# A change to a kernel

A Trainium2 kernel in raw Bass. Each change is traced through the code before it is run; then its result is given, and at the end why.

## The inputs

From the reference program:

~~~python
kernel_name = 'mk_sandwich_d1_jaxref_r4_5d108b'
~~~

The reference program's inputs, by name, type and shape:

~~~text
L0_attn_x: float32 [8, 2048, 256]
L0_attn_time_decay: float32 [256]
L0_attn_time_first: float32 [256]
L0_attn_time_mix_k: float32 [1, 1, 256]
L0_attn_time_mix_v: float32 [1, 1, 256]
L0_attn_time_mix_r: float32 [1, 1, 256]
L0_attn_Wk: float32 [256, 256]
L0_attn_Wv: float32 [256, 256]
L0_attn_Wr: float32 [256, 256]
L0_attn_Wo: float32 [256, 256]
L0_ffn_router_w: float32 [256, 8]
L0_ffn_w1: float32 [8, 256, 256]
L0_ffn_w2: float32 [8, 256, 256]
L0_ffn_shared_gate_up: float32 [256, 512]
L0_ffn_shared_down: float32 [256, 256]
L0_ffn_shared_gate_w: float32 [256, 1]
~~~

## The kernel

This version passes the check below. Parts that the changes do not touch are left out, as marked.

~~~python
from contextlib import ExitStack
import concourse.bass as bass
from concourse import mybir
ALU = mybir.AluOpType
ACT = mybir.ActivationFunctionType
AX_X = mybir.AxisListType.X
F32 = mybir.dt.float32
F32R = mybir.dt.float32r
BF16 = mybir.dt.bfloat16
U32 = mybir.dt.uint32
I32 = mybir.dt.int32
P = 128
TC = 512
NT = TC // P
EPS = 1e-5
# ... lines 16 to 22 stand in the diff
    E = w1.shape[0]
    H = D // P
    N = B * T
    NCH = N // TC
    assert D == 256 and E == 8 and T == CARRY * TC
    RW = E + 2
    CAP = N + BLK
    NB = 2 * N // BLK + E - 1
    NBP = NB + 1
    NJ = N // BLK
    x_v = x.rearrange("b (c j p) d -> (b c) p j d", j=NT, p=P)
    out_v = out.rearrange("b (c j p) d -> (b c) p j d", j=NT, p=P)
# ... lines 35 to 41 stand in the diff
        def sem(name):
            return ctx.enter_context(nc.semaphore(name))
        weh = sb("weh", [P, E * 1024], F32R)
        wel = sb("wel", [P, E * 1024], F32R)
        wqh = sb("wqh", [P, 3, 2, H, D], F32R)
        wql = sb("wql", [P, 3, 2, H, D], F32R)
        woh = sb("woh", [P, H, D], F32R)
        wol = sb("wol", [P, H, D], F32R)
        wgh = sb("wgh", [P, H, 2 * D], F32R)
        wgl = sb("wgl", [P, H, 2 * D], F32R)
        wdh = sb("wdh", [P, H, D], F32R)
        wdl = sb("wdl", [P, H, D], F32R)
# ... lines 54 to 56 left out
        hTh = sb("hTh", [P, H, TC + 1], F32R)
        hTl = sb("hTl", [P, H, TC + 1], F32R)
        h2h = sb("h2h", [P, H, TC], F32R)
        h2l = sb("h2l", [P, H, TC], F32R)
        rkh = sb("rkh", [P, H, TC], F32R)
        rkl = sb("rkl", [P, H, TC], F32R)
# ... lines 63 to 72 left out
        ee = sb("ee", [P, H, TC])
        st = sb("st", [P, 3, H, TC + 1])
        x1 = sb("x1", [P, NT, D])
        h2n = sb("h2n", [P, NT, XW])
        ysh = sb("ysh", [P, NT, D])
# ... lines 78 to 94 left out
        nb = sb("nb", [P, 4, NT])
        cst = sb("cst", [P, NCH, NT])
        csum = sb("csum", [P, 2, NT])
        lg = sb("lg", [P, NT, RW])
        top = sb("top", [P, NT, 8])
        idx = sb("idx", [P, NT, 8], U32)
# ... lines 101 to 103 left out
        ssum = sb("ssum", [P, NT])
        mm = sb("mm", [P, 2, NT, E])
        m12 = sb("m12", [P, NT, E], BF16)
        pm = sb("pm", [P, 2, NT, E])
        cwt = sb("cwt", [P, NT, E])
        pos = sb("pos", [P, NT, E])
# ... lines 110 to 118 stand in the diff
        wstep = sb("wstep", [P, E])
        ones8 = sb("ones8", [P, E])
        tabx = sb("tabx", [P, NBP], I32)
        tabe = sb("tabe", [P, NBP], I32)
        tabp = sb("tabp", [P, NBP], I32)
        tail = sb("tail", [P, E], I32)
        ioti = sb("ioti", [P, NBP], I32)
        iotb = sb("iotb", [P, NBP])
        iot2 = sb("iot2", [P, NBP])
        tbf = sb("tbf", [P, 2, NBP])
        PS = [ctx.enter_context(nc.psum_tensor(f"PS{i}", [P, TC], F32)) for i in range(8)]
        pA, pB, pC, pD = PS[0:2], PS[2:4], PS[4:6], PS[6:8]
# ... lines 131 to 138 left out
        s_const = sem("s_const")
        s_vec = sem("s_vec")
        s_prep = sem("s_prep")
# ... lines 142 to 153 left out
        s_nb = [sem(f"s_nb{n}") for n in range(4)]
# ... lines 155 to 191 left out
        s_ro = sem("s_ro")
# ... lines 193 to 200 left out
        s_shl = sem("s_shl")
        s_dn = sem("s_dn")
        s_ys = sem("s_ys")
        s_st1 = sem("s_st1")
        s_st2 = sem("s_st2")
# ... lines 206 to 216 stand in the diff
        s_xl = sem("s_xl")
        s_hid = sem("s_hid")
        s_sil = sem("s_sil")
        s_Th = sem("s_Th")
        s_ah = sem("s_ah")
        s_al2 = sem("s_al2")
        s_yp = sem("s_yp")
# ... lines 224 to 239 stand in the diff
            return flat(t).rearrange("p (j d) -> p j d", j=NT)
        hf = nx[:, :, :].rearrange("p j d -> p (j d)").rearrange("p (a t) -> p a t", a=H)
        xb = [flat(t)[:, 0:2 * XW].rearrange("p (j d) -> p j d", j=2) for t in (kk, vv, tr, dl)]
        sil = [flat(t)[:, 0:2 * D].rearrange("p (j d) -> p j d", j=2) for t in (al, be)]
        yb = [t[:, 0:2, :] for t in (xin, nx, x1)]
        xTh = [hTh[:, 0, 0:TC], rkh[:, 0, :]]
        xTl = [hTl[:, 0, 0:TC], rkl[:, 0, :]]
        aTh = [h2h[:, 0, :], shh[:, 0, :]]
        aTl = [h2l[:, 0, :], shl[:, 0, :]]
# ... lines 249 to 254 stand in the diff
        @block.sync
        def _(sp):
            with nc.allow_non_contiguous_dma(reason="small vectors, once"):
                for i, v in enumerate((mix_k, mix_v, mix_r)):
                    sp.dma_start(vec[:, i, :], v.rearrange("o t (a p) -> p (o t a)", p=P)).then_inc(s_vec, 16)
                for i, v in enumerate((u_in, decay)):
                    sp.dma_start(vec[:, 3 + i, :], v.rearrange("(a p) -> p a", p=P)).then_inc(s_vec, 16)
                sp.wait_ge(s_const, NCONST)
                sp.dma_start(rwf[:, :, 0:E], src_mat(router)).then_inc(s_vec, 16)
                sp.dma_start(rwf[:, :, E:E + 1], src_mat(gate_w)).then_inc(s_vec, 16)
            for m, parts in enumerate(loads):
                if m >= 4:
                    sp.wait_ge(s_wl, m - 3)
                for i, src in enumerate(parts):
                    w = src.shape[2]
                    dst = flat(stage[m % 4])[:, i * H * w:(i + 1) * H * w]
                    sp.dma_start(dst.rearrange("p (a n) -> p a n", a=H), src).then_inc(s_wld[m % 4], 16)
                if m == 3:
                    sp.dma_start(xin[:, :, :], x_v[0]).then_inc(s_x, 16)
            for i in range(FIRST, LAST + 1):
                if 0 <= i + 2 < NCH:
                    sp.wait_ge(s_nx, n(i + 1, NT, NT))
                    sp.dma_start(xin[:, :, :], x_v[i + 2]).then_inc(s_x, 16)
                if 0 <= i - 2 < NCH:
                    sp.wait_ge(s_ys, n(i - 2, NT, NT))
                    sp.dma_start(d_ys[i - 2], ysh[:, :, :].rearrange("p j d -> p (j d)")).then_inc(s_st2, 16)
                if 0 <= i - 1 < NCH:
                    sp.wait_ge(s_x1, n(i - 1, NT, NT))
                    sp.dma_start(d_x1[i - 1], x1[:, :, :].rearrange("p j d -> p (j d)")).then_inc(s_st1, 16)
                if 0 <= i < NCH:
                    if i:
                        sp.wait_ge(s_st1, 16 * i)
                        sp.wait_ge(s_h2, n(i - 1, NT, NT))
                    else:
                        sp.wait_ge(s_wl, NP)
                    sp.dma_start(x1[:, :, :], x_v[i]).then_inc(s_xr, 16)
            sp.wait_ge(s_zt, 1)
            sp.wait_ge(s_tab, 4)
            zt = h2n[:, 0:2, :]
            for e in range(E):
                r = sp.value_load(tail[0:1, e:e + 1], min_val=0, max_val=E * CAP - BLK)
                sp.dma_start(d_xd[bass.ds(r, BLK), :].rearrange("(p j) d -> p j d", p=P), zt).then_inc(s_tail, 16)
            sp.dma_start(d_xd[E * CAP:E * CAP + BLK, :].rearrange("(p j) d -> p j d", p=P), zt).then_inc(s_tail, 16)
            sp.wait_ge(s_tail, 16 * (E + 1))
# ... lines 299 to 318 stand in the diff
                if c < NCH:
# ... lines 320 to 325 stand in the diff
                    sp.wait_ge(s_res, n(m, NT, NT))
                    sp.dma_start(out_v[m], oC[m % 3][:, :, :]).then_inc(s_out[m % 3], 16)
            for i in range(3):
                sp.wait_ge(s_out[i], 16 * ((NCH - i + 2) // 3))
        @block.gpsimd
        def _(pool):
            g = nc.gpsimd
            g.memset(ident[:, :], 0.0).then_inc(s_const, 1)
            g.memset(lowf[:, :], 1.0).then_inc(s_const, 1)
            pool.wait_ge(s_const, 2)
            g.affine_select(out=ident[:, :], in_=ident[:, :], compare_op=ALU.not_equal, fill=1.0,
                            base=0, pattern=[[-1, P]], channel_multiplier=1).then_inc(s_const, 1)
            g.affine_select(out=lowf[:, :], in_=lowf[:, :], compare_op=ALU.is_gt, fill=0.0,
                            base=0, pattern=[[1, P]], channel_multiplier=-1).then_inc(s_const, 1)
            g.memset(rwf[:, :, :], 0.0).then_inc(s_const, 1)
            g.memset(mhalf[:, :], -0.5).then_inc(s_const, 1)
            g.memset(zero[:, :], 0.0).then_inc(s_const, 1)
# ... lines 343 to 348 stand in the diff
            for e in range(E):
                last = g.memset(iotac[:, e:e + 1], float(e * CAP))
            last.then_inc(s_const, 1)
            for e in range(E):
                last = g.memset(tb[:, e:e + 1], float(e * CAP))
            last.then_inc(s_const, 1)
            pool.wait_ge(s_const, NCONST)
            def norm_scale(w, c):
                pool.wait_ge(s_mv[w], n(c, NT, NT))
                g.tensor_scalar(var[:, w, :], mv[:, w, :, 1], EPS, None, ALU.add).then_inc(s_va[w], 1)
                g.tensor_scalar(nmn[:, w, :], mv[:, w, :, 0], -1.0, None, ALU.mult).then_inc(s_va[w], 1)
                pool.wait_ge(s_va[w], n(c, 2, 2))
                g.tensor_tensor(rstd[:, w, :], var[:, w, :], mhalf[:, :], ALU.pow).then_inc(s_rs[w], 1)
                pool.wait_ge(s_rs[w], c + 1)
                to = cst[:, c, :] if w == 1 else nb[:, w, :]
                g.tensor_tensor(to, nmn[:, w, :], rstd[:, w, :], ALU.mult).then_inc(s_nb[w], 1)
            for i in range(FIRST - 1, LAST + 1):
                m = i - 1
                if 0 <= m < NCH:
                    if m:
                        pool.wait_ge(s_x1, n(m - 1, NT, NT))
                    norm_scale(1, m)
                    if m:
                        pool.wait_ge(s_h2, n(m - 1, NT, NT))
                    norm_scale(2, m)
                    pool.wait_ge(s_h2, n(m, NT, NT))
                    pool.wait_ge(s_ro, n(m, NRO, R_CW))
                    for s in range(2):
                        for j in range(NT):
                            k = s * NT + j
                            g.indirect_dma_start(d_xd, bass.IndirectOffsetOnAxis(ap=ixs[:, k:k + 1], axis=0),
                                                 h2n[:, j, :], None).then_inc(s_sct, 16)
                if 0 <= i + 2 < NCH:
                    if i + 2:
                        pool.wait_ge(s_nx, n(i + 1, NT, NT))
                    norm_scale(0, i + 2)
# ... lines 385 to 415 stand in the diff
            copy = A.copy
            def all_of(t):
                return t[:, :, :].rearrange("p a n -> p (a n)")
            A.preload_act_table_set("natural_log_exp_and_others")
            act.wait_ge(s_vec, 16 * 7)
            A.activation(posw[:, :], vec[:, 4, :], ACT.Exp).then_inc(s_aprep, 1)
            copy(rwh[:, :, :], rwf[:, :, :]).then_inc(s_aprep, 1)
            act.wait_ge(s_const, NCONST)
            copy(lowb[:, :], lowf[:, :]).then_inc(s_aprep, 1)
            for i, t in enumerate((al, be, ee)):
                act.wait_ge(s_tmp, 4 * (i + 1))
                copy(wqh[:, i, :, :, :].rearrange("p s a n -> p (s a n)"), flat(t)).then_inc(s_wh, 1)
            act.wait_ge(s_tmp, 13)
            copy(all_of(woh), x1[:, 0:2, :].rearrange("p j d -> p (j d)")).then_inc(s_wh, 1)
            act.wait_ge(s_wld[2], 16)
            copy(all_of(wgh), flat(tr)).then_inc(s_wh, 1)
            act.wait_ge(s_wld[3], 16)
            copy(all_of(wdh), flat(dl)[:, 0:H * D]).then_inc(s_wh, 1)
            for e in range(E):
# ... lines 435 to 441 stand in the diff
                    act.wait_ge(s_sc, n(i - 1, 4, 4))
                for a in range(H):
                    act.wait_ge(s_pk, n(i, 2, a + 1))
                    copy(kk[:, a, :], pA[a][:, :]).then_inc(s_k, 1)
            def v_out(i):
                if i:
                    act.wait_ge(s_ev, i)
                for a in range(H):
                    act.wait_ge(s_pv, n(i, 2, a + 1))
                    copy(vv[:, a, :], pD[a][:, :]).then_inc(s_v, 1)
            def x_normed(c):
                act.wait_ge(s_x, 16 * (c + 1))
                act.wait_ge(s_nb[0], c + 1)
# ... lines 455 to 458 left out
                for j in range(NT):
                    A.activation(nx[:, j, :], xin[:, j, :], ACT.Identity, bias=nb[:, 0, j:j + 1],
                                 scale=rstd[:, 0, j:j + 1]).then_inc(s_nx, 1)
            def shared_out(m):
                act.wait_ge(s_ro, n(m, NRO, R_SG))
# ... lines 464 to 486 left out
            def turned_high(c):
                if c:
                    act.wait_ge(s_pr, n(c - 1, 2, 2))
                if c % CARRY == 0:
                    copy(hTh[:, :, 0], zero[:, :]).then_inc(s_hh, 1)
                else:
                    copy(hTh[:, :, 0], hTh[:, :, TC].bitcast(F32)).then_inc(s_hh, 1)
                act.wait_ge(s_hh, n(c, 3, 1))
                for a in range(H):
                    act.wait_ge(s_T1, n(c, 2, a + 1))
                    copy(hTh[:, a, 1:TC + 1], pB[a][:, :]).then_inc(s_hh, 1)
            def h2_normed(m):
# ... lines 499 to 502 left out
                act.wait_ge(s_nb[2], m + 1)
# ... lines 504 to 506 left out
            def h2_high(m):
# ... lines 508 to 510 left out
                for a in range(H):
                    act.wait_ge(s_T2, n(m, 2, a + 1))
                    copy(h2h[:, a, :], pC[a][:, :]).then_inc(s_h2h, 1)
# ... lines 514 to 525 left out
            def gate_weight(m):
                act.wait_ge(s_ro, n(m, NRO, R_EX))
                A.activation(sgt[:, :], lg[:, :, E], ACT.Tanh, scale=0.5).then_inc(s_sg, 1)
            def routed_exps(m):
                act.wait_ge(s_ro, n(m, NRO, R_EX))
# ... lines 531 to 536 left out
            def shared_high(m):
# ... lines 538 to 540 left out
                copy(shh[:, :, :], hf).then_inc(s_shh, 1)
            def rw_high(i):
# ... lines 543 to 545 left out
                copy(rkh[:, :, :], ee[:, :, :]).then_inc(s_rkh, 1)
# ... lines 547 to 578 left out
            for t in range(NB + 2):
                if t < NB:
                    act.wait_ge(s_Tx, t + 1)
                    if t >= 2:
                        act.wait_ge(s_hid, t - 1)
                    copy(xTh[t % 2], PS[t % 2][:, :]).then_inc(s_xh, 1)
                u = t - 1
                if 0 <= u < NB:
                    act.wait_ge(s_hid, u + 1)
# ... lines 588 to 597 stand in the diff
                if c >= 3:
                    act.wait_ge(s_out[c % 3], 16 * (c // 3))
                for j in range(NT):
                    A.activation(oC[c % 3][:, j, :], accC[c % 3][:, j, :], ACT.Identity,
                                 bias=csum[:, c % 2, j:j + 1]).then_inc(s_res, 1)
        @block.vector
        def _(dve):
            V = nc.vector
            dve.wait_ge(s_vec, 16 * 7)
            dve.wait_ge(s_aprep, 2)
            V.tensor_scalar(negw[:, :], posw[:, :], -1.0, None, ALU.mult).then_inc(s_prep, 1)
            V.tensor_scalar(omm[:, :, :], vec[:, 0:3, :], -1.0, 1.0, ALU.mult, ALU.add).then_inc(s_prep, 1)
# ... lines 610 to 616 stand in the diff
                src = flat(stage[i // 2])[:, (i % 2) * H * D:(i % 2 + 1) * H * D]
                for s in range(2):
                    for a in range(H):
                        m = vec[:, i, a:a + 1] if s == 0 else omm[:, i, a:a + 1]
                        V.tensor_scalar(flat(temp[i])[:, (s * H + a) * D:(s * H + a + 1) * D],
                                        src[:, a * D:(a + 1) * D], m, None, ALU.mult).then_inc(s_tmp, 1)
            V.tensor_scalar(x1[:, 0:2, :].rearrange("p j d -> p (j d)"), flat(vv)[:, H * D:2 * H * D], -0.5, None,
                            ALU.mult).then_inc(s_tmp, 1)
            dve.wait_ge(s_tmp, 13)
            for i in range(3):
                dve.wait_ge(s_wh, i + 1)
                V.tensor_tensor(wql[:, i, :, :, :].rearrange("p s a n -> p (s a n)"), flat(temp[i]),
                                wqh[:, i, :, :, :].rearrange("p s a n -> p (s a n)").bitcast(F32), ALU.subtract
                                ).then_inc(*((s_wl, 1) if i == 1 else (s_mats, 1)))
            def low_part(lo, src, hi):
                V.tensor_tensor(lo, src, hi.bitcast(F32), ALU.subtract).then_inc(s_wl, 1)
# ... lines 633 to 645 left out
            def stats(w, c, tile):
# ... lines 647 to 650 left out
                if c:
                    dve.wait_ge(s_nb[w], c)
# ... lines 653 to 660 left out
            def running_max(i):
                if i % CARRY == 0:
                    V.memset(st[:, 0, :, 0:1], -1e30).then_inc(s_cy, 1)
                    V.memset(st[:, 1:3, :, 0:1], 0.0).then_inc(s_cy, 1)
                else:
                    V.tensor_copy(st[:, 0, :, 0:1], st[:, 0, :, TC:TC + 1]).then_inc(s_cy, 1)
                    V.tensor_copy(st[:, 1:3, :, 0:1], st[:, 1:3, :, TC:TC + 1]).then_inc(s_cy, 1)
                dve.wait_ge(s_cy, n(i, 2, 2))
                for a in range(H):
                    dve.wait_ge(s_k, n(i, 2, a + 1))
                    V.tensor_tensor_scan(st[:, 0, a, 1:TC + 1], negw[:, a:a + 1].to_broadcast([P, TC]),
                                         kk[:, a, :], st[:, 0, a, 0:1], ALU.add, ALU.max).then_inc(s_pm, 1)
                dve.wait_ge(s_pm, n(i, 2, 2))
                V.tensor_tensor(dl[:, :, :], kk[:, :, :], st[:, 0, :, 0:TC], ALU.subtract).then_inc(s_dl, 1)
# ... lines 675 to 677 left out
            def residual(m):
                dve.wait_ge(s_xr, 16 * (m + 1))
                dve.wait_ge(s_rs[1], m + 1)
                for j in range(NT):
                    V.scalar_tensor_tensor(out=x1[:, j, :], in0=o_tile(j), scalar=rstd[:, 1, j:j + 1],
                                           in1=x1[:, j, :], op0=ALU.mult, op1=ALU.add).then_inc(s_x1, 1)
# ... lines 684 to 686 left out
            def scans(i):
                dve.wait_ge(s_be, i + 1)
                dve.wait_ge(s_v, n(i, 2, 2))
                V.tensor_tensor(kk[:, :, :], be[:, :, :], vv[:, :, :], ALU.mult).then_inc(s_bv, 1)
                dve.wait_ge(s_al, i + 1)
                for a in range(H):
                    V.tensor_tensor_scan(st[:, 1, a, 1:TC + 1], al[:, a, :], be[:, a, :], st[:, 1, a, 0:1],
                                         ALU.mult, ALU.add).then_inc(s_sc, 1)
                dve.wait_ge(s_bv, i + 1)
                for a in range(H):
                    V.tensor_tensor_scan(st[:, 2, a, 1:TC + 1], al[:, a, :], kk[:, a, :], st[:, 2, a, 0:1],
                                         ALU.mult, ALU.add).then_inc(s_sc, 1)
            def quotient(i):
                dve.wait_ge(s_E, n(i, 2, 2))
                if i % CARRY == 0:
                    V.memset(ee[:, :, 0:1], 1.0).then_inc(s_e0, 1)
                    dve.wait_ge(s_e0, i // CARRY + 1)
                dve.wait_ge(s_sc, n(i, 4, 4))
                V.scalar_tensor_tensor(out=al[:, :, :], in0=ee[:, :, :], scalar=EBOUND, in1=st[:, 1, :, 0:TC],
                                       op0=ALU.min, op1=ALU.add).then_inc(s_den, 1)
                V.scalar_tensor_tensor(out=dl[:, :, :], in0=ee[:, :, :], scalar=EBOUND, in1=vv[:, :, :],
                                       op0=ALU.min, op1=ALU.mult).then_inc(s_ev, 1)
                dve.wait_ge(s_ev, i + 1)
                V.tensor_tensor(dl[:, :, :], dl[:, :, :], st[:, 2, :, 0:TC], ALU.add).then_inc(s_num, 1)
            def turned_low(c):
# ... lines 712 to 715 left out
                else:
                    V.tensor_copy(hTl[:, :, 0], hTl[:, :, TC].bitcast(F32)).then_inc(s_hl, 1)
                dve.wait_ge(s_hl, n(c, 3, 1))
                for a in range(H):
                    dve.wait_ge(s_hh, n(c, 3, a + 2))
                    V.tensor_tensor(hTl[:, a, 1:TC + 1], pB[a][:, :], hTh[:, a, 1:TC + 1].bitcast(F32),
                                    ALU.subtract).then_inc(s_hl, 1)
# ... lines 723 to 727 left out
            def route(m):
# ... lines 729 to 731 left out
                V.tensor_copy(lg[:, :, :], pD[0][:, 0:NT * RW].rearrange("p (j e) -> p j e", j=NT)).then_inc(s_ro, 1)
                dve.wait_ge(s_ro, n(m, NRO, R_LG))
                for j in range(NT):
                    last = V.max(top[:, j, :], lg[:, j, 0:E])
                last.then_inc(s_ro, 1)
                dve.wait_ge(s_ro, n(m, NRO, R_TOP))
                V.tensor_tensor(ex[:, :, :], lg[:, :, 0:E], top[:, :, 0:1].to_broadcast([P, NT, E]), ALU.subtract
                                ).then_inc(s_ro, 1)
                for j in range(NT):
                    last = V.max_index(idx[:, j, :], top[:, j, :], lg[:, j, 0:E])
                last.then_inc(s_ro, 1)
                dve.wait_ge(s_ro, n(m, NRO, R_IDX))
                V.tensor_copy(idf[:, :, :], idx[:, :, :]).then_inc(s_ro, 1)
                dve.wait_ge(s_ro, n(m, NRO, R_IDF))
                experts = iota8[:, :].unsqueeze(1).to_broadcast([P, NT, E])
                V.tensor_tensor(mm[:, 0, :, :], experts, idf[:, :, 0:1].to_broadcast([P, NT, E]), ALU.is_equal)
                V.tensor_tensor(mm[:, 1, :, :], experts, idf[:, :, 1:2].to_broadcast([P, NT, E]), ALU.is_equal
                                ).then_inc(s_ro, 1)
                dve.wait_ge(s_ro, n(m, NRO, R_MM))
                V.tensor_tensor(m12[:, :, :], mm[:, 0, :, :], mm[:, 1, :, :], ALU.add).then_inc(s_ro, 1)
            def place(m):
                dve.wait_ge(s_rk, m + 1)
                V.tensor_tensor(pos[:, :, :], pD[1][:, 0:NT * E].rearrange("p (j e) -> p j e", j=NT),
                                tb[:, :].unsqueeze(1).to_broadcast([P, NT, E]), ALU.add).then_inc(s_ro, 1)
                dve.wait_ge(s_ro, n(m, NRO, R_POS))
                V.tensor_tensor(tb[:, :], tb[:, :], pD[1][:, NT * E:(NT + 1) * E], ALU.add).then_inc(s_ro, 1)
# ... lines 758 to 769 stand in the diff
                dve.wait_ge(s_ro, n(m, NRO, R_SUM))
# ... lines 771 to 777 stand in the diff
            def receptance(i):
                dve.wait_ge(s_num, i + 1)
                dve.wait_ge(s_tr, n(i, 2, 2))
                V.scalar_tensor_tensor(out=dl[:, :, :], in0=tr[:, :, :], scalar=1.0, in1=dl[:, :, :],
                                       op0=ALU.add, op1=ALU.mult).then_inc(s_q, 1)
                dve.wait_ge(s_r0, i + 1)
                V.tensor_tensor(al[:, :, :], al[:, :, :], be[:, :, :], ALU.mult).then_inc(s_nw, 1)
                dve.wait_ge(s_nw, n(i, 2, 1))
                V.scalar_tensor_tensor(out=al[:, :, :], in0=al[:, :, :], scalar=2.0, in1=be[:, :, :],
                                       op0=ALU.subtract, op1=ALU.mult).then_inc(s_nw, 1)
                dve.wait_ge(s_nw, n(i, 2, 2))
                dve.wait_ge(s_q, i + 1)
                V.tensor_tensor(ee[:, :, :], al[:, :, :], dl[:, :, :], ALU.mult).then_inc(s_rw, 1)
            def receptance_low(i):
# ... lines 792 to 794 left out
                V.tensor_tensor(rkl[:, :, :], ee[:, :, :], rkh[:, :, :].bitcast(F32), ALU.subtract).then_inc(s_rkl, 1)
            def shared(m):
                for f in range(H):
                    dve.wait_ge(s_hs, n(m, 2, f + 1))
                    dve.wait_ge(s_up, n(m, 2, f + 1))
                    V.tensor_tensor(hf[:, f, :], hf[:, f, :], pB[f][:, :], ALU.mult).then_inc(s_mul, 1)
# ... lines 801 to 835 left out
            def step(k):
                dve.wait_ge(s_tb, k)
            dve.wait_ge(s_ro, NCH * NRO)
            V.tensor_tensor(cnt[:, :], tb[:, :], iotac[:, :], ALU.subtract).then_inc(s_tb, 1)
            V.tensor_copy(tail[:, :], tb[:, :]).then_inc(s_tab, 1)
            V.tensor_scalar(iot2[:, :], iotb[:, :], float(BLK), None, ALU.mult).then_inc(s_tb, 1)
            step(2)
            V.tensor_tensor(big[:, :, 0:NJ], cnt[:, :].unsqueeze(2).to_broadcast([P, E, NJ]),
                            iot2[:, 0:NJ].unsqueeze(1).to_broadcast([P, E, NJ]), ALU.is_gt).then_inc(s_tb, 1)
            step(3)
            V.tensor_reduce(nbk[:, :], big[:, :, 0:NJ], AX_X, ALU.add).then_inc(s_tb, 1)
            step(4)
            V.tensor_tensor_scan(cum[:, :], ones8[:, :], nbk[:, :], zero[:, 0:1], ALU.mult, ALU.add).then_inc(s_tb, 1)
            V.tensor_scalar(wstep[:, :], nbk[:, :], -float(BLK), float(CAP), ALU.mult, ALU.add).then_inc(s_tb, 1)
            step(6)
            V.tensor_tensor(big[:, :, :], iotb[:, :].unsqueeze(1).to_broadcast([P, E, NBP]),
                            cum[:, :].unsqueeze(2).to_broadcast([P, E, NBP]), ALU.is_ge).then_inc(s_tb, 1)
            step(7)
            V.tensor_reduce(tbf[:, 0, :], big[:, :, :].rearrange("p e b -> p b e"), AX_X, ALU.add).then_inc(s_tb, 1)
            step(8)
            V.tensor_tensor(big[:, :, :], big[:, :, :], wstep[:, :].unsqueeze(2).to_broadcast([P, E, NBP]), ALU.mult
                            ).then_inc(s_tb, 1)
            step(9)
            V.tensor_reduce(tbf[:, 1, :], big[:, :, :].rearrange("p e b -> p b e"), AX_X, ALU.add).then_inc(s_tb, 1)
            step(10)
            V.tensor_tensor(tbf[:, 1, :], tbf[:, 1, :], iot2[:, :], ALU.add).then_inc(s_tb, 1)
            step(11)
# ... lines 863 to 903 stand in the diff
                for j in range(NT):
                    V.scalar_tensor_tensor(out=accC[c % 3][:, j, :], in0=accC[c % 3][:, j, :],
                                           scalar=rstd[:, 3, j:j + 1], in1=xC[c % 3][:, j, :],
# ... lines 907 to 913 stand in the diff
        @block.tensor
        def _(pe):
            mm_ = nc.tensor.matmul
            def transposes(src, bank, done):
# ... lines 918 to 929 left out
            def down(m):
                pe.wait_ge(s_shh, m + 1)
                pe.wait_ge(s_shl, n(m, 2, 2))
                for j in range(NT):
                    ins = product(pB[j // 2][:, (j % 2) * D:(j % 2 + 1) * D],
# ... lines 935 to 963 left out
            def values(i):
                if i >= 2:
                    pe.wait_ge(s_ro, n(i - 2, NRO, R_TB))
# ... lines 967 to 995 left out
            def gate_product(m):
                pe.wait_ge(s_tr, n(min(m + 1, NCH - 1), 2, 2))
                gate_up_product(m, 0, pA, s_gt)
            def up_product(m):
                if m + 2 < NCH:
# ... lines 1001 to 1003 left out
            def ranks(m):
                pe.wait_ge(s_ro, n(m, NRO, R_M12))
                if m + 1 < NCH:
                    pe.wait_ge(s_v, n(m + 1, 2, 2))
                lot = m12[:, :, :].rearrange("p j e -> p (j e)")
                mm_(pD[1][:, 0:NT * E], lowb[:, :], lot, start=True, stop=False)
                for j in range(NT - 1):
                    for k in range(j + 1, NT):
                        mm_(pD[1][:, k * E:(k + 1) * E], oneb[:, :], m12[:, j, :], start=False, stop=False)
                for j in range(NT):
                    ins = mm_(pD[1][:, NT * E:(NT + 1) * E], oneb[:, :], m12[:, j, :], start=False,
# ... lines 1015 to 1021 stand in the diff
                own, nxt, prv, old = 0 <= i < NCH, 0 <= i + 1 < NCH, 0 <= i - 1 < NCH, 0 <= i - 2 < NCH
                if old:
                    down(i - 2)
                if prv:
# ... lines 1026 to 1032 left out
                if prv:
                    T2(i - 1)
                    router_product(i - 1)
                    gate_product(i - 1)
                    up_product(i - 1)
                    ranks(i - 1)
                if nxt:
                    keys(i + 1)
            pe.wait_ge(s_tab, 4)
            pe.wait_ge(s_ys, n(NCH - 1, NT, NT))
            def block_in(t):
                pe.wait_ge(s_xb[t % 4], 16 * (t // 4 + 1))
                if t >= 2:
                    pe.wait_ge(s_xl, t - 1)
                for a in range(H):
                    for j in range(2):
                        ins = nc.tensor.transpose(PS[t % 2][:, a * D + j * P:a * D + (j + 1) * P],
                                                  xb[t % 4][:, j, a * P:(a + 1) * P], ident[:, :])
                ins.then_inc(s_Tx, 1)
            def expert(lh, ll, to, base):
                for j in range(2):
                    todo = []
                    for a in range(H):
                        at = slice(a * D + j * P, a * D + (j + 1) * P)
                        cols = bass.ds(base + a * D, D)
                        todo += [(lh[:, at], weh[:, cols]), (lh[:, at], wel[:, cols]), (ll[:, at], weh[:, cols])]
                    for k, (l, r) in enumerate(todo):
                        ins = mm_(to[:, j * D:(j + 1) * D], l, r, start=(k == 0), stop=(k == len(todo) - 1))
# ... lines 1061 to 1067 left out
            def block_turn(u):
                pe.wait_ge(s_sil, u + 1)
                if u >= 2:
                    pe.wait_ge(s_al2, u - 1)
                for f in range(2):
                    for j in range(2):
                        ins = nc.tensor.transpose(pC[u % 2][:, f * D + j * P:f * D + (j + 1) * P],
                                                  sil[u % 2][:, j, f * P:(f + 1) * P], ident[:, :])
                ins.then_inc(s_Th, 1)
            def block_out(w, e):
                pe.wait_ge(s_ah, w + 1)
                pe.wait_ge(s_al2, w + 1)
# ... lines 1080 to 1096 stand in the diff
_FFN = ["L0_ffn_router_w", "L0_ffn_w1", "L0_ffn_w2", "L0_ffn_shared_gate_up", "L0_ffn_shared_down",
        "L0_ffn_shared_gate_w"]
def kernel(**inputs):
    import numpy as _np
    import concourse.bacc as _bacc
# ... lines 1102 to 1105 left out
    for name in ["L0_attn_x"] + _VECTORS + _TURNED + _FFN:
# ... lines 1107 to 1109 left out
        args.append(nc.dram_tensor(f"in_{name}", a.shape, _mybir.dt.from_np(a.dtype), kind="ExternalInput").ap())
    shape = arrays["in_L0_attn_x"].shape
    out = nc.dram_tensor("out", shape, _mybir.dt.float32, kind="ExternalOutput").ap()
# ... lines 1113 to 1115 left out
~~~

## The check

Each version is built for the chip and then run in the instruction-level simulator with its race detector on. The run must end, and the outputs must be finite and agree with the reference within bounds. A version can fail by a data race, a semaphore race, a deadlock, NaN or inf, wrong values, a read of memory that it has not written, or a refusal by the build. The simulator fills memory that was never written with NaN and refuses most reads of bytes that still belong to an earlier tile. The race detector takes semaphore waits and drains, with what follows from them, as order. Queue order serves between TensorE's matmuls and transposes, except in the row-tile case below; on another engine it does not order a compute instruction's write after an earlier compute instruction's read, whatever the distance. It also counts as data races, when nothing orders them, two engines on one PSUM bank and 32-partition quadrant, reads included; two matmuls from different row tiles of one tiling mode into one bank and quadrant; and two Pool instructions in which different Q7 cores both read or both write the same 16 partitions, the cores being counted from each operand's start partition. A wait on an engine's compute instruction covers its earlier compute instructions. Most reads of SBUF or PSUM bytes last written under another tensor's name are refused, padding included.

## Change 1, to the kernel above

~~~diff
--- before.py
+++ after.py
@@ -16,7 +16,7 @@
 EBOUND = 2.0 ** 57
 CARRY = 4
 BLK = 256
-XW = 264
+XW = 272
 def rwkv_moe(nc, x, decay, u_in, mix_k, mix_v, mix_r, wkT, wvT, wrT, woT, router, w1, w2,
              gate_up, down, gate_w, out):
     B, T, D = x.shape
@@ -35,7 +35,7 @@
     d_x1 = nc.dram_tensor("d_x1", [NCH, P, NT * D], F32).ap()
     d_ys = nc.dram_tensor("d_ys", [NCH, P, NT * D], F32).ap()
     d_xd = nc.dram_tensor("d_xd", [E * CAP + BLK, XW], F32).ap()
-    d_y = nc.dram_tensor("d_y", [NB * BLK, D], F32).ap()
+    d_y = nc.dram_tensor("d_y", [2 * N + 1, D], F32).ap()
     with ExitStack() as ctx:
         def sb(name, shape, dt=F32):
             return ctx.enter_context(nc.sbuf_tensor(name, shape, dt))
@@ -110,9 +110,13 @@
         tb = sb("tb", [P, E])
         sgt = sb("sgt", [P, NT])
         sgw = sb("sgw", [P, 2, NT])
-        posa = sb("posa", [P, NCH, 2 * NT])
+        posa = sb("posa", [P, 2 * NT])
         ixs = sb("ixs", [P, 2 * NT], U32)
-        ixc = sb("ixc", [P, NCH * 2 * NT], U32)
+        toki = sb("toki", [P, NT], I32)
+        tok = sb("tok", [P, NT])
+        mt = sb("mt", [P, NT, E])
+        cwb = sb("cwb", [P, 8, 2])
+        ixb = sb("ixb", [P, 8, 2], U32)
         cnt = sb("cnt", [P, E])
         nbk = sb("nbk", [P, E])
         cum = sb("cum", [P, E])
@@ -206,11 +210,11 @@
         s_sct = sem("s_sct")
         s_zt = sem("s_zt")
         s_tb = sem("s_tb")
-        s_ix = sem("s_ix")
+        s_tok = sem("s_tok")
         s_tab = sem("s_tab")
-        s_ixc = sem("s_ixc")
         s_tail = sem("s_tail")
         s_xb = [sem(f"s_xb{i}") for i in range(4)]
+        s_tl = sem("s_tl")
         s_yo = [sem(f"s_yo{i}") for i in range(3)]
         s_Tx = sem("s_Tx")
         s_xh = sem("s_xh")
@@ -224,16 +228,17 @@
         s_y = sem("s_y")
         s_ca = [sem(f"s_ca{i}") for i in range(3)]
         s_cx = [sem(f"s_cx{i}") for i in range(3)]
-        s_g0 = [sem(f"s_g0{i}") for i in range(3)]
-        s_g1 = [sem(f"s_g1{i}") for i in range(3)]
+        s_c0 = [sem(f"s_c0{i}") for i in range(2)]
+        s_c1 = [sem(f"s_c1{i}") for i in range(2)]
+        s_sum = sem("s_sum")
         s_cc = sem("s_cc")
         s_fin = sem("s_fin")
         s_res = sem("s_res")
         s_out = [sem(f"s_out{i}") for i in range(3)]
-        (R_LG, R_TOP, R_EX, R_IDX, R_IDF, R_MM, R_M12, R_POS, R_TB, R_PM, R_POSA, R_IX, R_SUM, R_CWT, R_CW,
-         R_SG) = range(1, 17)
-        NRO = 16
-        NCONST = 13
+        (R_LG, R_TOP, R_EX, R_IDX, R_IDF, R_MM, R_M12, R_POS, R_TB, R_PM, R_POSA, R_IX, R_MT, R_DST, R_SUM, R_CWT,
+         R_CW, R_SG) = range(1, 19)
+        NRO = 18
+        NCONST = 14
         def n(c, per, k):
             return c * per + k
         def rows(t):
@@ -249,6 +254,10 @@
         accC = [rows(t) for t in (kk, vv, tr)]
         xC = [rows(t) for t in (dl, al, be)]
         oC = [xin, nx, x1]
+        stf = st[:, :, :, :].rearrange("p k a t -> p (k a t)")
+        y0C = [rows(ee), ysh[:, :, :]]
+        y1C = [stf[:, i * TC * H:(i + 1) * TC * H].rearrange("p (j d) -> p j d", j=NT) for i in range(2)]
+        y_v = d_y[1:2 * N + 1, :].rearrange("(s c j p) d -> s c p j d", s=2, j=NT, p=P)
         big = st[:, :, :, :].rearrange("p k a t -> p (k a t)")[:, 0:E * NBP].rearrange("p (e b) -> p e b", e=E)
         FIRST, LAST = -1, NCH + 1
         block = ctx.enter_context(nc.Block())
@@ -299,20 +308,14 @@
             def load_block(b):
                 if b >= 4:
                     sp.wait_ge(s_Tx, b - 3)
-                    sp.wait_ge(s_y, 2 * (b - 3))
+                    sp.wait_ge(s_tl, 2 * (b - 3))
                 r = sp.value_load(tabx[0:1, b:b + 1], min_val=0, max_val=E * CAP)
                 sp.dma_start(xb[b % 4], d_xd[bass.ds(r, BLK), :].rearrange("(p j) d -> p j d", p=P)
                              ).then_inc(s_xb[b % 4], 16)
-            for b in range(4):
+            for b in range(NB):
                 load_block(b)
-            for b in range(NB):
-                sp.wait_ge(s_y, 2 * (b + 1))
-                sp.dma_start(d_y[b * BLK:(b + 1) * BLK, :].rearrange("(p j) d -> p j d", p=P), yb[b % 3]
-                             ).then_inc(s_yo[b % 3], 16)
-                if b + 4 < NB:
-                    load_block(b + 4)
             for i in range(3):
-                sp.wait_ge(s_yo[i], 16 * ((NB - i + 2) // 3))
+                sp.wait_ge(s_yo[i], 32 * ((NB - i + 2) // 3))
             sp.wait_ge(s_st1, 16 * NCH)
             sp.wait_ge(s_st2, 16 * NCH)
             for c in range(NCH + 2):
@@ -320,6 +323,10 @@
                     if c >= 3:
                         sp.wait_ge(s_res, n(c - 3, NT, NT))
                     sp.dma_start(accC[c % 3], d_ys[c].rearrange("p (j d) -> p j d", j=NT)).then_inc(s_ca[c % 3], 16)
+                    if c >= 2:
+                        sp.wait_ge(s_sum, 2 * (c - 1))
+                    sp.dma_start(y0C[c % 2], y_v[0, c]).then_inc(s_c0[c % 2], 16)
+                    sp.dma_start(y1C[c % 2], y_v[1, c]).then_inc(s_c1[c % 2], 16)
                     sp.dma_start(xC[c % 3], d_x1[c].rearrange("p (j d) -> p j d", j=NT)).then_inc(s_cx[c % 3], 16)
                 if c >= 2:
                     m = c - 2
@@ -343,6 +350,7 @@
             g.memset(oneb[:, :], 1.0).then_inc(s_const, 1)
             g.memset(ones8[:, :], 1.0).then_inc(s_const, 1)
             g.iota(ioti[:, :], [[1, NBP]], base=0, channel_multiplier=0).then_inc(s_const, 1)
+            g.iota(toki[:, :], [[P, NT]], base=1, channel_multiplier=1).then_inc(s_const, 1)
             for e in range(E):
                 last = g.memset(iota8[:, e:e + 1], float(e))
             last.then_inc(s_const, 1)
@@ -385,31 +393,20 @@
             pool.wait_ge(s_sct, 16 * 2 * NT * NCH)
             pool.wait_ge(s_T2, n(NCH - 1, 2, 2))
             g.memset(h2n[:, 0:2, :], 0.0).then_inc(s_zt, 1)
-            pool.wait_ge(s_ixc, 1)
-            for i in range(3):
-                pool.wait_ge(s_yo[i], 16 * ((NB - i + 2) // 3))
-            def gather(c, s):
-                for j in range(NT):
-                    k = c * 2 * NT + s * NT + j
-                    g.indirect_dma_start(accC[c % 3][:, j, :], None, d_y,
-                                         bass.IndirectOffsetOnAxis(ap=ixc[:, k:k + 1], axis=0),
-                                         compute_op=ALU.add).then_inc((s_g0, s_g1)[s][c % 3], 16)
-            for c in range(NCH + 2):
-                if c < NCH:
-                    pool.wait_ge(s_ca[c % 3], 16 * (c // 3 + 1))
-                    gather(c, 0)
-                if 1 <= c <= NCH:
-                    pool.wait_ge(s_g0[(c - 1) % 3], 16 * NT * ((c - 1) // 3 + 1))
-                    gather(c - 1, 1)
-                if c >= 2:
-                    m = c - 2
-                    if m:
-                        pool.wait_ge(s_fin, n(m - 1, NT, NT))
-                    norm_scale(3, m)
-                    pool.wait_ge(s_nb[3], m + 1)
-                    if m >= 2:
-                        pool.wait_ge(s_res, n(m - 2, NT, NT))
-                    g.tensor_tensor(csum[:, m % 2, :], nb[:, 3, :], cst[:, m, :], ALU.add).then_inc(s_cc, 1)
+            for w in range(NB):
+                pool.wait_ge(s_tl, 2 * (w + 1))
+                pool.wait_ge(s_y, 2 * (w + 1))
+                for j in range(2):
+                    g.indirect_dma_start(d_y, bass.IndirectOffsetOnAxis(ap=ixb[:, w % 8, j:j + 1], axis=0),
+                                         yb[w % 3][:, j, :], None).then_inc(s_yo[w % 3], 16)
+            for m in range(NCH):
+                if m:
+                    pool.wait_ge(s_fin, n(m - 1, NT, NT))
+                norm_scale(3, m)
+                pool.wait_ge(s_nb[3], m + 1)
+                if m >= 2:
+                    pool.wait_ge(s_res, n(m - 2, NT, NT))
+                g.tensor_tensor(csum[:, m % 2, :], nb[:, 3, :], cst[:, m, :], ALU.add).then_inc(s_cc, 1)
         @block.scalar
         def _(act):
             A = nc.scalar
@@ -435,7 +432,7 @@
                 m = 4 + e
                 act.wait_ge(s_wld[m % 4], 16 * ((2, 2, 1, 1)[m % 4] + 2 * (m // 4)))
                 copy(weh[:, e * 1024:(e + 1) * 1024], flat(stage[m % 4])).then_inc(s_wh, 1)
-            act.wait_ge(s_prep, 4)
+            act.wait_ge(s_prep, 5)
             act.wait_ge(s_wl, NP)
             def k_out(i):
                 if i:
@@ -588,10 +585,12 @@
                     if u >= 2:
                         act.wait_ge(s_Th, u - 1)
                     A.activation(sil[u % 2].rearrange("p j d -> p (j d)"), pB[u % 2][:, :], ACT.Silu).then_inc(s_sil, 1)
-                    act.wait_ge(s_Th, u + 1)
-                    if u >= 2:
-                        act.wait_ge(s_yp, u - 1)
-                    copy(aTh[u % 2], pC[u % 2][:, :]).then_inc(s_ah, 1)
+                v = t - 2
+                if 0 <= v < NB:
+                    act.wait_ge(s_Th, v + 1)
+                    if v >= 2:
+                        act.wait_ge(s_yp, v - 1)
+                    copy(aTh[v % 2], pC[v % 2][:, :]).then_inc(s_ah, 1)
             for c in range(NCH):
                 act.wait_ge(s_fin, n(c, NT, NT))
                 act.wait_ge(s_cc, c + 1)
@@ -610,7 +609,8 @@
             V.tensor_tensor(rwl[:, :, :], rwf[:, :, :], rwh[:, :, :].bitcast(F32), ALU.subtract).then_inc(s_prep, 1)
             dve.wait_ge(s_const, NCONST)
             V.tensor_copy(iotb[:, :], ioti[:, :]).then_inc(s_prep, 1)
-            dve.wait_ge(s_prep, 4)
+            V.tensor_copy(tok[:, :], toki[:, :]).then_inc(s_prep, 1)
+            dve.wait_ge(s_prep, 5)
             temp = (al, be, ee)
             for i in range(3):
                 dve.wait_ge(s_wld[i // 2], 32)
@@ -758,12 +758,18 @@
                 V.tensor_tensor(pm[:, :, :, :], mm[:, :, :, :], pos[:, :, :].unsqueeze(1).to_broadcast([P, 2, NT, E]),
                                 ALU.mult).then_inc(s_ro, 1)
                 dve.wait_ge(s_ro, n(m, NRO, R_PM))
-                V.tensor_reduce(posa[:, m, :], pm[:, :, :, :].rearrange("p s j e -> p (s j) e"), AX_X, ALU.add
+                V.tensor_reduce(posa[:, :], pm[:, :, :, :].rearrange("p s j e -> p (s j) e"), AX_X, ALU.add
                                 ).then_inc(s_ro, 1)
                 dve.wait_ge(s_ro, n(m, NRO, R_POSA))
                 if m:
                     dve.wait_ge(s_sct, 16 * 2 * NT * m)
-                V.tensor_copy(ixs[:, :], posa[:, m, :]).then_inc(s_ro, 1)
+                V.tensor_copy(ixs[:, :], posa[:, :]).then_inc(s_ro, 1)
+                V.tensor_tensor(mt[:, :, :], m12[:, :, :], tok[:, :].unsqueeze(2).to_broadcast([P, NT, E]), ALU.mult
+                                ).then_inc(s_ro, 1)
+                dve.wait_ge(s_ro, n(m, NRO, R_MT))
+                V.scalar_tensor_tensor(out=h2n[:, :, D + E:XW], in0=mm[:, 1, :, :], scalar=float(N), in1=mt[:, :, :],
+                                       op0=ALU.mult, op1=ALU.add).then_inc(s_ro, 1)
+                V.tensor_scalar(tok[:, :], tok[:, :], float(TC), None, ALU.add).then_inc(s_tok, 1)
             def weights(m):
                 dve.wait_ge(s_pw, m + 1)
                 V.tensor_reduce(ssum[:, :], pw[:, :, :], AX_X, ALU.add).then_inc(s_ro, 1)
@@ -771,7 +777,7 @@
                 V.reciprocal(ssum[:, :], ssum[:, :])
                 V.tensor_tensor(cwt[:, :, :], m12[:, :, :], pw[:, :, :], ALU.mult).then_inc(s_ro, 1)
                 dve.wait_ge(s_ro, n(m, NRO, R_CWT))
-                V.tensor_tensor(h2n[:, :, D:XW], cwt[:, :, :], ssum[:, :].unsqueeze(2).to_broadcast([P, NT, E]),
+                V.tensor_tensor(h2n[:, :, D:D + E], cwt[:, :, :], ssum[:, :].unsqueeze(2).to_broadcast([P, NT, E]),
                                 ALU.mult).then_inc(s_ro, 1)
                 dve.wait_ge(s_sg, m + 1)
                 V.tensor_scalar(sgw[:, m % 2, :], sgt[:, :], 0.5, 0.5, ALU.mult, ALU.add).then_inc(s_ro, 1)
@@ -863,41 +869,47 @@
             V.tensor_scalar(tabx[:, :], tbf[:, 1, :], float(E * CAP), None, ALU.min).then_inc(s_tab, 1)
             V.tensor_scalar(tabe[:, :], tbf[:, 0, :], float(E - 1), None, ALU.min).then_inc(s_tab, 1)
             V.tensor_scalar(tabp[:, :], tbf[:, 0, :], float(E - 1), 1024.0, ALU.min, ALU.mult).then_inc(s_tab, 1)
-            where = big[:, :, :].rearrange("p e b -> p (e b)")[:, 0:NCH * 2 * NT]
-            at = posa[:, :, :].rearrange("p c k -> p (c k)")
-            step(11)
-            for k in range(1, E):
-                e = E - k
-                V.tensor_scalar(where, at, float(e * CAP), wstep[:, e - 1:e], ALU.is_ge, ALU.mult).then_inc(s_ix, 1)
-                dve.wait_ge(s_ix, 2 * k - 1)
-                V.tensor_tensor(at, at, where, ALU.subtract).then_inc(s_ix, 1)
-                dve.wait_ge(s_ix, 2 * k)
-            V.tensor_copy(ixc[:, :], at).then_inc(s_ixc, 1)
             dve.wait_ge(s_tab, 4)
             dve.wait_ge(s_st1, 16 * NCH)
+            def ends(t):
+                e = dve.value_load(tabe[0:1, t:t + 1], min_val=0, max_val=E - 1)
+                if t >= 8:
+                    dve.wait_ge(s_yo[(t - 8) % 3], 32 * ((t - 8) // 3 + 1))
+                V.tensor_copy(cwb[:, t % 8, :], xb[t % 4][:, :, bass.ds(e + D, 1)].rearrange("p j o -> p (j o)")
+                              ).then_inc(s_tl, 1)
+                V.tensor_copy(ixb[:, t % 8, :], xb[t % 4][:, :, bass.ds(e + (D + E), 1)].rearrange("p j o -> p (j o)")
+                              ).then_inc(s_tl, 1)
             def y_out(w):
-                e = dve.value_load(tabe[0:1, w:w + 1], min_val=0, max_val=E - 1)
                 dve.wait_ge(s_yp, w + 1)
                 if w >= 3:
-                    dve.wait_ge(s_yo[w % 3], 16 * (w // 3))
+                    dve.wait_ge(s_yo[w % 3], 32 * (w // 3))
                 for j in range(2):
                     V.tensor_scalar(yb[w % 3][:, j, :], pD[w % 2][:, j * D:(j + 1) * D],
-                                    xb[w % 4][:, j, bass.ds(e + D, 1)], None, ALU.mult).then_inc(s_y, 1)
-            for t in range(NB + 2):
+                                    cwb[:, w % 8, j:j + 1], None, ALU.mult).then_inc(s_y, 1)
+            for t in range(NB + 3):
                 if t < NB:
                     dve.wait_ge(s_xh, t + 1)
                     if t >= 2:
                         dve.wait_ge(s_hid, t - 1)
                     V.tensor_tensor(xTl[t % 2], PS[t % 2][:, :], xTh[t % 2].bitcast(F32), ALU.subtract).then_inc(s_xl, 1)
-                u = t - 1
-                if 0 <= u < NB:
-                    dve.wait_ge(s_ah, u + 1)
-                    if u >= 2:
-                        dve.wait_ge(s_yp, u - 1)
-                    V.tensor_tensor(aTl[u % 2], pC[u % 2][:, :], aTh[u % 2].bitcast(F32), ALU.subtract
+                    ends(t)
+                v = t - 2
+                if 0 <= v < NB:
+                    dve.wait_ge(s_ah, v + 1)
+                    if v >= 2:
+                        dve.wait_ge(s_yp, v - 1)
+                    V.tensor_tensor(aTl[v % 2], pC[v % 2][:, :], aTh[v % 2].bitcast(F32), ALU.subtract
                                     ).then_inc(s_al2, 1)
-                if t >= 2:
-                    y_out(t - 2)
+                if t >= 3:
+                    y_out(t - 3)
+            def total(c):
+                dve.wait_ge(s_ca[c % 3], 16 * (c // 3 + 1))
+                dve.wait_ge(s_c0[c % 2], 16 * (c // 2 + 1))
+                V.tensor_tensor(accC[c % 3], accC[c % 3], y0C[c % 2], ALU.add).then_inc(s_sum, 1)
+                dve.wait_ge(s_c1[c % 2], 16 * (c // 2 + 1))
+                dve.wait_ge(s_sum, 2 * c + 1)
+                V.tensor_tensor(accC[c % 3], accC[c % 3], y1C[c % 2], ALU.add).then_inc(s_sum, 1)
+                dve.wait_ge(s_sum, 2 * c + 2)
             def final(c):
                 dve.wait_ge(s_cx[c % 3], 16 * (c // 3 + 1))
                 dve.wait_ge(s_rs[3], c + 1)
@@ -907,7 +919,7 @@
                                            op0=ALU.mult, op1=ALU.add).then_inc(s_fin, 1)
             for c in range(NCH + 1):
                 if c < NCH:
-                    dve.wait_ge(s_g1[c % 3], 16 * NT * (c // 3 + 1))
+                    total(c)
                     stats(3, c, lambda j: accC[c % 3][:, j, :])
                 if c:
                     final(c - 1)
@@ -1015,7 +1027,7 @@
                               stop=(j == NT - 1))
                 ins.then_inc(s_rk, 1)
             pe.wait_ge(s_const, NCONST)
-            pe.wait_ge(s_prep, 4)
+            pe.wait_ge(s_prep, 5)
             pe.wait_ge(s_aprep, 3)
             pe.wait_ge(s_wl, NP)
             for i in range(FIRST, LAST + 1):
@@ -1080,17 +1092,17 @@
                 if w >= 2:
                     pe.wait_ge(s_y, 2 * (w - 1))
                 expert(aTh[w % 2], aTl[w % 2], pD[w % 2], e + 2 * D).then_inc(s_yp, 1)
-            for t in range(NB + 2):
+            for t in range(NB + 3):
                 if t < NB:
                     block_in(t)
                 if 0 <= t - 1 < NB:
                     e = pe.value_load(tabp[0:1, t - 1:t], min_val=0, max_val=(E - 1) * 1024)
                     block_hidden(t - 1, e)
-                if t >= 2:
-                    e = pe.value_load(tabp[0:1, t - 2:t - 1], min_val=0, max_val=(E - 1) * 1024)
-                    block_out(t - 2, e)
-                if 0 <= t - 1 < NB:
-                    block_turn(t - 1)
+                if 0 <= t - 2 < NB:
+                    block_turn(t - 2)
+                if t >= 3:
+                    e = pe.value_load(tabp[0:1, t - 3:t - 2], min_val=0, max_val=(E - 1) * 1024)
+                    block_out(t - 3, e)
 _VECTORS = ["L0_attn_time_decay", "L0_attn_time_first", "L0_attn_time_mix_k", "L0_attn_time_mix_v",
             "L0_attn_time_mix_r"]
 _TURNED = ["L0_attn_Wk", "L0_attn_Wv", "L0_attn_Wr", "L0_attn_Wo"]
~~~

### Trace

1. The hunks in order:
- XW goes 264 to 272, which affects `h2n`, `d_xd`, `xb` and `zt`. `d_y` becomes `[2N+1, D]`.
- `posa` shrinks and `ixc` goes. `toki`, `tok`, `mt`, `cwb`, `ixb` are new.
- Semaphores: `s_tok`, `s_tl`, `s_c0`, `s_c1`, `s_sum` are in; `s_ix`, `s_ixc`, `s_g0`, `s_g1` are out. NRO is 18, NCONST 14.
- `y0C`, `y1C` and `y_v` are views.
- SP loads all blocks in one loop. Pool stores the blocks by indirect scatter. SP fetches y0 and y1.
- Pool gains an iota. The ACT copy of `aTh` moves to t-2.
- DVE gains a `tok` copy, the destination columns in `place`, `ends`, a y_out that reads `cwb`, and `total`.
- The PE loop becomes four stages deep.

2. Constants. `s_const` counts ident, lowf, two selects, rwf, mhalf, zero, oneb, ones8, ioti, toki, iota8, iotac, tb: 14, equal to NCONST. `s_prep` counts negw, omm, rwl, iotb, tok: 5, as the ACT, DVE and PE waits ask. `toki` is read after `wait_ge(s_const, NCONST)`. Closed.

3. `s_ro`. `place` now adds R_MT=13 (mt) and R_DST=14 (h2n columns). `weights` follows with SUM 15, CWT 16, CW 17, SG 18. The new increments sit after R_IX and match the enum. The tok update uses `s_tok`, so NRO=18 holds.

4. Is `tok` safe with no wait on `s_tok`? The add comes after `wait_ge(s_ro, R_MT)`, which covers the read by `mt`. The next chunk reads tok after the R_SUM wait of this chunk, whose instruction is later on DVE than the add. That wait covers the earlier instruction. `posa` is rewritten in chunk m after the R_PM wait, which covers the older ixs copy. `mt` is covered the same way.

5. Does the write of `h2n[:, :, D+E:XW]` meet chunk m-1's scatter? `dve.wait_ge(s_sct, 16 * 2 * NT * m)` stands before it. The scatter of m waits for R_CW=17, above R_DST=14. The final memset of h2n waits for all scatters. Columns 264 to 271 are written for all four j before the scatter reads them.

6. Values. toki[p,j]=1+p+128j, plus 512 per chunk. The destination column of a chosen expert is tok, plus N for slot 1. `y_v` starts at row 1 and splits (s c j p), so row 1+sN+512c+128j+p matches. Padding rows of a block are zeros from `zt`, giving index 0 and weight 0; row 0 of `d_y` is a dump that nobody reads. All rows 1 to 2N get one writer each, so no read of unwritten DRAM follows. Indices stay below 2^24 for usual N, so the fp32 path is exact.

7. Row 0: do unordered scatters collide? Two blocks' or two j's scatters may both write row 0 in flight, and one DMA can name it repeatedly. The Trainium skill's DMA page says that a repeated index leaves one writer's data; here all writers carry 0 and no one reads it, so the values are harmless. Whether the race detector resolves the indirect rows and reports this write pair is not shown by the printed lines. The passing d_xd scatters also fly together, but to distinct rows, so they do not settle it. This stays an open risk.

8. Block pipeline by hand. PE at t does block_in(t), hidden(t-1), turn(t-2), out(t-3). turn(u) needs silu(u), which ACT issues in its iteration u+1 after hidden(u), a PE job of iteration u+1. out(w) needs `s_ah` w+1: the ACT copy sits at iteration w+2, after turn(w) of PE iteration w+2. `s_al2` w+1 comes at DVE iteration w+2. y_out(w) sits at DVE iteration w+3. At the ends, ACT range NB+2 gives v=NB-1, and DVE and PE ranges NB+3 give w=NB-1. No cycle shows.

9. Slot reuse. The Silu into `sil[u % 2]` waits s_Th u-1, that is turn(u-2). `aTh` waits s_yp v-1, that is out(v-2). turn(u) waits s_al2 u-1 before it rewrites pC. pD waits s_y 2(w-1). These four alternate by two and hold in the deeper pipeline.

10. `ends(t)`. It reads `xb[t % 4]` after s_xh t+1, which follows s_Tx and through it `s_xb`. The slot is reloaded at b=t+4 after s_tl 2(t+1) and s_Tx t+1. The `cwb` read in y_out(w) follows s_yp w+1, from PE's wait on s_al2 w+1, whose DVE instruction is later than ends(w). That orders the read after the write. For t>=8 (t=8: slot 0, wait `s_yo[0]` at 32) both cwb and ixb are free, since the scatter of t-8 waited for s_y of that block.

11. `s_yo`. Each block gives 32. Could block w's scatter fill the count owed by w-3? y_out(w) waits 32*(w//3) first, and Pool waits s_y, so two blocks of one residue never fly together. The final count 32*((NB-i+2)//3) is 32 times the number of blocks with that residue.

12. Combine. y0C is `ee` and `ysh`; `ysh` is freed by s_st2. y1C takes elements 0 to 2047 of st's 3078. `big` shares st, but SP has waited s_tab 4, after the last use of big; the later users of big are removed. Reloading at c waits `s_sum` 2(c-1), that is both adds of total(c-2). `total` waits 2c+1 between its adds and 2c+2 before stats. SP's loads at c need only total(c-2) and s_res(c-3), and its store needs s_res(c-2), so it advances.

13. Pool tail. With the gather waits gone, does nb or csum lose order? norm_scale(3,m) waits s_va, whose instructions come after csum(m-1), so the nb read is covered. csum reuse waits s_res(m-2).

14. Build. The column copy has count-1 `o` merged into j with step XW, which gives a two-element stride and is legal for DVE. Offsets reach 271, inside XW. SBUF change is about 450 B more less 64 B per chunk, small. The semaphore count falls.

15. Forecast: counts, reuse and values close. The riskiest new access by buffer is cwb/ixb reuse, closed by `dve.wait_ge(s_yo[(t - 8) % 3], ...)`. The remaining doubt is the shared dump row 0 of `d_y`, where a race report is possible. A pass is the likelier result.

Verdict before the run: it passes the check (chance of passing: 66 in 100).

### Result

The version failed with a data race.

~~~text
RaceCondition: Single-core race (core 0)
WRITE(d_y) without proper synchronization with prior op WRITE(d_y) that updates s_yo1 to 176, but this WRITE only waited on s_yo1 >= 160. Both are SDMA packets (numbered per (queue, engine) ring, over the whole run, in the order their producers registered them): prior is packets on SWDGE queue 0 (qPoolDynamic) engines 8,9,10,11,12,13,14,15 (#288 on engine 0); current is packets on SWDGE queue 0 (qPoolDynamic) engines 8,9,10,11,12,13,14,15 (#289 on engine 0): the two DMAs spray these bytes over their engines differently (or the simulator does not know which engine moves which byte of one of the [cut]
Prior Instruction I-4676 :  PL DMACopy out=[dt.float32@d_y_set:[[256, 32769], [1, 256]]] in=[dt.float32@nx_set:[[1024, 128], [1, 256]], dt.uint32@ixb_set:[[16, 128], [1, 1]], R[Pool_last_index_4674]] queue=qPoolDynamic mode=Copy oob_is_err=True cce_op=AluOpType.bypass single_packet=False ant_dge_precooked=False  update:S[s_yo1]+=16
Current Instruction I-4679 :  PL DMACopy out=[dt.float32@d_y_set:[[256, 32769], [1, 256]]] in=[dt.float32@nx_set+256:[[1024, 128], [1, 256]], dt.uint32@ixb_set+1:[[16, 128], [1, 1]], R[Pool_last_index_4677]] queue=qPoolDynamic mode=Copy oob_is_err=True cce_op=AluOpType.bypass single_packet=False ant_dge_precooked=False  update:S[s_yo1]+=16
~~~

## Trying a fix

Step 7 found it, and step 15 kept it as the remaining doubt: I-4676 and I-4679 are the j=0 and j=1 scatters of block 16, updating s_yo1 to 176 after 160, and both name row 0 of d_y. The repair must supply distinct dump rows; the message is cut.

~~~diff
--- before.py
+++ after.py
@@ -36,5 +36,6 @@
     d_ys = nc.dram_tensor("d_ys", [NCH, P, NT * D], F32).ap()
     d_xd = nc.dram_tensor("d_xd", [E * CAP + BLK, XW], F32).ap()
-    d_y = nc.dram_tensor("d_y", [2 * N + 1, D], F32).ap()
+    DUMP = 6
+    d_y = nc.dram_tensor("d_y", [2 * N + DUMP * P, D], F32).ap()
     with ExitStack() as ctx:
         def sb(name, shape, dt=F32):
@@ -113,6 +114,6 @@
         posa = sb("posa", [P, 2 * NT])
         ixs = sb("ixs", [P, 2 * NT], U32)
-        toki = sb("toki", [P, NT], I32)
-        tok = sb("tok", [P, NT])
+        toki = sb("toki", [P, DUMP + NT], I32)
+        tok = sb("tok", [P, DUMP + NT])
         mt = sb("mt", [P, NT, E])
         cwb = sb("cwb", [P, 8, 2])
@@ -258,5 +259,5 @@
         y0C = [rows(ee), ysh[:, :, :]]
         y1C = [stf[:, i * TC * H:(i + 1) * TC * H].rearrange("p (j d) -> p j d", j=NT) for i in range(2)]
-        y_v = d_y[1:2 * N + 1, :].rearrange("(s c j p) d -> s c p j d", s=2, j=NT, p=P)
+        y_v = d_y[DUMP * P:2 * N + DUMP * P, :].rearrange("(s c j p) d -> s c p j d", s=2, j=NT, p=P)
         big = st[:, :, :, :].rearrange("p k a t -> p (k a t)")[:, 0:E * NBP].rearrange("p (e b) -> p e b", e=E)
         FIRST, LAST = -1, NCH + 1
@@ -351,5 +352,5 @@
             g.memset(ones8[:, :], 1.0).then_inc(s_const, 1)
             g.iota(ioti[:, :], [[1, NBP]], base=0, channel_multiplier=0).then_inc(s_const, 1)
-            g.iota(toki[:, :], [[P, NT]], base=1, channel_multiplier=1).then_inc(s_const, 1)
+            g.iota(toki[:, :], [[P, DUMP + NT]], base=0, channel_multiplier=1).then_inc(s_const, 1)
             for e in range(E):
                 last = g.memset(iota8[:, e:e + 1], float(e))
@@ -765,10 +766,11 @@
                     dve.wait_ge(s_sct, 16 * 2 * NT * m)
                 V.tensor_copy(ixs[:, :], posa[:, :]).then_inc(s_ro, 1)
-                V.tensor_tensor(mt[:, :, :], m12[:, :, :], tok[:, :].unsqueeze(2).to_broadcast([P, NT, E]), ALU.mult
+                toks = tok[:, DUMP:DUMP + NT]
+                V.tensor_tensor(mt[:, :, :], m12[:, :, :], toks.unsqueeze(2).to_broadcast([P, NT, E]), ALU.mult
                                 ).then_inc(s_ro, 1)
                 dve.wait_ge(s_ro, n(m, NRO, R_MT))
                 V.scalar_tensor_tensor(out=h2n[:, :, D + E:XW], in0=mm[:, 1, :, :], scalar=float(N), in1=mt[:, :, :],
                                        op0=ALU.mult, op1=ALU.add).then_inc(s_ro, 1)
-                V.tensor_scalar(tok[:, :], tok[:, :], float(TC), None, ALU.add).then_inc(s_tok, 1)
+                V.tensor_scalar(toks, toks, float(TC), None, ALU.add).then_inc(s_tok, 1)
             def weights(m):
                 dve.wait_ge(s_pw, m + 1)
@@ -878,6 +880,6 @@
                 V.tensor_copy(cwb[:, t % 8, :], xb[t % 4][:, :, bass.ds(e + D, 1)].rearrange("p j o -> p (j o)")
                               ).then_inc(s_tl, 1)
-                V.tensor_copy(ixb[:, t % 8, :], xb[t % 4][:, :, bass.ds(e + (D + E), 1)].rearrange("p j o -> p (j o)")
-                              ).then_inc(s_tl, 1)
+                V.tensor_tensor(ixb[:, t % 8, :], xb[t % 4][:, :, bass.ds(e + (D + E), 1)].rearrange("p j o -> p (j o)"),
+                                tok[:, 2 * (t % 3):2 * (t % 3) + 2], ALU.max).then_inc(s_tl, 1)
             def y_out(w):
                 dve.wait_ge(s_yp, w + 1)
~~~

Columns 0 to 5 of tok hold rows 0 to 767, and real destinations start at 768, so the max changes only padding. Three neighbouring blocks get disjoint dump rows; block w reuses those of w-3, whose s_yo count y_out(w) awaited before s_y. Counts stay, and the tables grow by 48 bytes per partition. The risks are the build's view of a tensor_tensor with a register offset, and a second fault behind this one. Chance of passing: 80 in 100.

The patched version passed the check.

The pass confirms that the rows shared by padding were the fault, and no second one showed; it was not run on a chip. The patch cures it: padding in any three consecutive blocks gets its own rows, and reuse three blocks later rests on the `s_yo` wait already in `y_out`. No wait is added, so neighbouring scatters stay unordered; that they now pass shows that the check compares the rows they name, not the whole of `d_y` that the message prints. The word "must" in the try is too strong: making each scatter wait for the full `s_yo` count of the one before it would also order the writes to row 0, at the cost of running the scatters one by one. The price is 767 more rows of `d_y` and 48 bytes per partition. No other printed place needs mending.

## Why change 1 failed

The check's rule decides it: two DMAs' writes of the same DRAM bytes that no wait or drain orders are a race, whatever the values. Before the change SP stored each block to its own rows, `d_y[b * BLK:(b + 1) * BLK, :]`, padding included, so no two stores met.

The clash is confined to the check: `y_v` starts at row 1, nobody reads row 0, and every write to it carries zeros. Not run on a chip.

The trace in hindsight. Step 7 reached the cause: "Two blocks' or two j's scatters may both write row 0 in flight". It left open whether the detector resolves indirect rows, and step 15 still called a pass the likelier result. The check states its rule by unordered accesses, and nothing in it exempts equal data or an unread row, so the suspicion should have weighed more than the harmless values.

The overlap itself could have been made certain. `NB = 2 * N // BLK + E - 1` leaves (E - 1) * BLK = 1792 padding rows whatever the router does, all with index 0. They lie in at most 135 blocks, so some block has at least 14 of them, in both j columns, and no wait stands between its two `indirect_dma_start` calls. "May" in step 7 was too weak.

Step 15 named `cwb`/`ixb` reuse as the riskiest new access, though row 0 was the place with no closing line. Step 11 closes the count between blocks of one residue, which does not order the two scatters inside one block. The patched version relies on that same wait to reuse its padding rows every third block.

To carry over. When a change turns block stores into indirect scatters, count the padding rows and see which destination they share; under this race check a shared dump row written by unordered DMAs fails even if every value is zero and nobody reads it.
